# A change to a kernel

A Trainium2 kernel in Tile. Each change is traced through the code before it is run; then its result is given, and at the end why.

## The inputs

From the reference program:

~~~python
kernel_name = 'mk_gnn_preln_d1_gnn_r8_98e71b'
_drawn_inputs = setup_inputs
def setup_inputs(seed: int=0):
    np.random.seed(seed)
    _w = jnp.asarray
    def _rec_inputs():
        import jax
        import jax.numpy as jnp
        _gk = jax.random.key(seed)
        x = -0.0005121 + 1.001 * jax.random.normal(jax.random.fold_in(_gk, 1), (12500, 64), jnp.float32)
        _s = jax.random.randint(jax.random.fold_in(_gk, 2), (100000,), 0, 12500, jnp.int32)
        _d = jax.random.randint(jax.random.fold_in(_gk, 3), (100000,), 0, 12500, jnp.int32)
        _loop = jnp.arange(12500, dtype=jnp.int32)
        src = jnp.concatenate([_s, _d, _loop])
        dst = jnp.concatenate([_d, _s, _loop])
        _o = jnp.argsort(dst, stable=True)
        src = src[_o]
        dst = dst[_o]
        edge_weight1 = jax.random.uniform(jax.random.fold_in(_gk, 12), (212500, 1), jnp.float32, 0.0, 0.999999)
        return (x, src, dst, edge_weight1)
    x, src, dst, edge_weight1 = _rec_inputs()
    def _L0_gnn_setup():
        import jax, jax.numpy as jnp
        import numpy as np
        N_NODES = 6250
        N_EDGES = 100000
        NODE_NF = 64
        HIDDEN_NF = 128
        def _linear_params(key, fan_in, fan_out):
            kw, kb = jax.random.split(key)
            bound = 1.0 / np.sqrt(fan_in)
            W = jax.random.uniform(kw, (fan_in, fan_out), minval=-bound, maxval=bound, dtype=jnp.float32)
            b = jax.random.uniform(kb, (fan_out,), minval=-bound, maxval=bound, dtype=jnp.float32)
            return (W, b)
        key = jax.random.key(seed)
        ks = jax.random.split(key, 8)
        h = jax.random.normal(ks[0], (N_NODES, NODE_NF), dtype=jnp.float32)
        row = jax.random.randint(ks[1], (N_EDGES,), 0, N_NODES)
        col = jax.random.randint(ks[2], (N_EDGES,), 0, N_NODES)
        dist = jax.random.uniform(ks[3], (N_EDGES, 1), dtype=jnp.float32)
        eW1, eb1 = _linear_params(ks[4], 2 * NODE_NF + 1, HIDDEN_NF)
        eW2, eb2 = _linear_params(ks[5], HIDDEN_NF, HIDDEN_NF)
        nW1, nb1 = _linear_params(ks[6], HIDDEN_NF + NODE_NF, HIDDEN_NF)
        nW2, nb2 = _linear_params(ks[7], HIDDEN_NF, NODE_NF)
        return {'h': h, 'row': row, 'col': col, 'dist': dist, 'eW1': eW1, 'eb1': eb1, 'eW2': eW2, 'eb2': eb2, 'nW1': nW1, 'nb1': nb1, 'nW2': nW2, 'nb2': nb2}
    _L0_gnn_all = _L0_gnn_setup()
    _L0_gnn_in = {k: v for k, v in _L0_gnn_all.items() if k in ('eW1', 'eb1', 'eW2', 'eb2', 'nW1', 'nb1', 'nW2', 'nb2')}
    del _L0_gnn_all
    return {'x': x, 'src': src, 'dst': dst, 'edge_weight1': edge_weight1, 'L0_gnn_eW1': _L0_gnn_in['eW1'], 'L0_gnn_eb1': _L0_gnn_in['eb1'], 'L0_gnn_eW2': _L0_gnn_in['eW2'], 'L0_gnn_eb2': _L0_gnn_in['eb2'], 'L0_gnn_nW1': _L0_gnn_in['nW1'], 'L0_gnn_nb1': _L0_gnn_in['nb1'], 'L0_gnn_nW2': _L0_gnn_in['nW2'], 'L0_gnn_nb2': _L0_gnn_in['nb2']}
def setup_inputs(seed=0):
    import zlib
    import numpy as np
    out = dict(_drawn_inputs(seed))
    spreads = {}
    factors = {'edge_weight1': 43.543, 'L0_gnn_eb1': 2.706, 'L0_gnn_nb1': 4.602}
    for name, (base, spread) in spreads.items():
        noise = np.random.default_rng([zlib.crc32(name.encode()), seed]).standard_normal(out[name].shape)
        drawn = base * np.exp(spread * noise) if base else spread * noise
        out[name] = jnp.asarray(drawn.astype(out[name].dtype))
    for name, factor in factors.items():
        out[name] = (out[name] * factor).astype(out[name].dtype)
    return out
~~~

## The kernel

This version passes the check below. Parts that the changes do not touch are left out, as marked.

~~~python
import itertools
from contextlib import ExitStack
import concourse.bass as bass
import concourse.tile as tile
from concourse import mybir
from concourse._compat import with_exitstack
from concourse.masks import make_identity
F32 = mybir.dt.float32
F32R = mybir.dt.float32r
F16 = mybir.dt.float16
BF16 = mybir.dt.bfloat16
I32 = mybir.dt.int32
AF = mybir.ActivationFunctionType
OP = mybir.AluOpType
AX = mybir.AxisListType
PSUM = bass.MemoryType.PSUM
DRAM = bass.MemoryType.DRAM
P = 128
L = 125
WL = 60
STEP = 25
SPAN = 3 * STEP + WL
FEW = 12
HB = 64
BLK = 1024
HALF = BLK // 2
TB = BLK // P
PAIR = 2 * BLK
G = 4
# ... lines 30 to 33 left out
ENDS = [P * sum(n for n, _, _ in LEVELS[: w + 1]) for w in range(len(LEVELS))]
SURE = [end - spare for end, (_, _, spare) in zip(ENDS, LEVELS)]
ROWS = ENDS[-1]
# ... lines 37 to 41 left out
def rows_of(ap, parts):
    return bass.AP(tensor=ap.tensor, offset=ap.offset, ap=[[0, parts], [1, ap.shape[-1]]])
def halves(ap):
    return ap.bitcast(F32R)
@with_exitstack
def tile_gnn(ctx: ExitStack, tc: tile.TileContext, x, src, dst, ew, eW1, eb1, eW2, eb2, nW1, nb1, nW2, nb2, out):
    nc = tc.nc
    N, D = x.shape
    H = eW2.shape[0]
    E = src.shape[0]
    assert D == 64 and H == P and N % L == 0
    NB = N // L
    assert NB % G == 0 and NB <= P
    NP = -(-E // PAIR)
    LAST = E - (NP - 1) * PAIR
    PAD = PAIR - LAST
    assert LEVELS[-1][1] == -(-E // BLK) and PAD < BLK and PAD % FEW == 0 and (-PAD) % HALF >= FEW
    const = ctx.enter_context(tc.tile_pool(name="const", bufs=1))
    dram = ctx.enter_context(tc.tile_pool(name="dram", bufs=1, space=DRAM))
    q = dram.tile([(NB * CAP + 1) * P, W], F32, name="q")
    zeros = const.tile([ZP, P * G * W // ZP], F32, name="zeros")
    nc.gpsimd.memset(zeros, 0.0)
    quads = q[: NB * ROWS, :].rearrange("(b s) w -> b (s w)", s=G * ROWS)
    fills = [
        (w, B, r)
        for w, (_, _, spare) in enumerate(LEVELS)
        for r in range(SURE[w], ENDS[w], P)
        for B in range(0, NB // G, ZB)
    ]
    ready_at = {w: FILL0 + FILL_EACH * i + FILL_LATE for i, (w, _, _) in enumerate(fills)}
    filled = {w: [] for w in ready_at}
    def fill(w, B, r):
        part = quads[B : B + ZB, r * G * W : min(r + P, ENDS[w]) * G * W].rearrange("b (r n) -> r b n", r=ZP)
        i = nc.scalar.dma_start(part, zeros[:, None, : part.shape[-1]].to_broadcast(list(part.shape))).ins
        for group in ("rows", "loads"):
            tc.declare_no_dep(i, group=group, reason="rows of ranks that lie before the empty slots")
        tc.add_to_no_dep_group(f"fills{w}", i)
        filled[w].append(i.name)
    def rows16(dma, to, of):
        for part in (slice(0, 112), slice(112, L)):
            dma(to[part], of[part])
# ... lines 83 to 88 stand in the diff
    nc.vector.tensor_copy(identb, ident)
    part_i = const.tile([P, 1], I32, name="part_i")
    nc.gpsimd.iota(part_i, pattern=[[0, 1]], base=0, channel_multiplier=1)
    part = const.tile([P, 1], F32, name="part")
    nc.vector.tensor_copy(part, part_i)
    part1 = const.tile([P, 1], F32, name="part1")
    nc.vector.tensor_scalar(part1, part, 1.0, None, op0=OP.add)
    nodes_i = const.tile([P, L], I32, name="nodes_i")
    nc.gpsimd.iota(nodes_i, pattern=[[1, L]], base=1, channel_multiplier=0)
    nodes1 = const.tile([P, L], F32, name="nodes1")
    nc.vector.tensor_copy(nodes1, nodes_i)
    diff = const.tile([P, P], I32, name="diff")
    nc.gpsimd.iota(diff, pattern=[[1, P]], base=0, channel_multiplier=-1)
    w1 = const.tile([P, 2, H], F32, name="w1")
    w1n = const.tile([P, H], F32, name="w1n")
# ... lines 104 to 120 stand in the diff
    nc.vector.scalar_tensor_tensor(same, plus, -float(HB), part, op0=OP.mult, op1=OP.add)
    nc.vector.tensor_scalar(plus, same, float(WL + 2), None, op0=OP.is_equal)
    nc.vector.scalar_tensor_tensor(same, plus, -1e6, same, op0=OP.mult, op1=OP.add)
# ... lines 124 to 131 stand in the diff
    nc.vector.tensor_scalar(since, diff, 0.5, float(G), op0=OP.is_lt, op1=OP.mult)
    earlier = const.tile([P, TB, TB], BF16, name="earlier")
    nc.vector.memset(earlier, 0.0)
    for j in range(1, TB):
# ... lines 136 to 141 stand in the diff
    tb = dram.tile([P * NB, 2 * H], F32, name="tb")
    ews = dram.tile([2, NP, 2, 2, HALF], F32, name="ews")
    rowsD = const.tile([NP, 2, 2, HALF], BF16, name="rowsD")
    tb0 = dram.tile([P * NE, 2 * H], F32, name="tb0")
    ta_buckets, tb_buckets = (t.rearrange("(l b) f -> l b f", b=NB) for t in (ta, tb))
    def product(s, hr, ps, tag, to):
        abs_ = []
        for a in range(2):
            half = slice(a * D, (a + 1) * D)
            ab = ps.tile([P, G // 2, H], F32, name="ab", tag=tag)
            for i in range(G // 2):
                nc.tensor.matmul(ab[:, i], hr[half, i, :], w1[half, s, :], start=True, stop=True)
            abs_.append(ab)
        to = to.rearrange("l (i a) k h -> l a k i h", a=2)
        for a in range(2):
            nc.scalar.copy(halves(to[:, a, 0]), abs_[a])
# ... lines 158 to 211 stand in the diff
    wk = ctx.enter_context(tc.tile_pool(name="wk", bufs=2))
    cnt = ctx.enter_context(tc.tile_pool(name="cnt", bufs=1))
    qsp = ctx.enter_context(tc.tile_pool(name="qs", bufs=8))
    top = ctx.enter_context(tc.tile_pool(name="to", bufs=6))
    with ExitStack() as work:
        mm = work.enter_context(tc.tile_pool(name="mm", bufs=4, space=PSUM))
        p2p = work.enter_context(tc.tile_pool(name="p2", bufs=2, space=PSUM))
        sgp = work.enter_context(tc.tile_pool(name="sg", bufs=1, space=PSUM))
        work.enter_context(
            tc.manual_schedule(
                engines={mybir.EngineType.PE, mybir.EngineType.DVE, mybir.EngineType.Activation, mybir.EngineType.SP}
            )
        )
        misc = sgp.tile([P, 2 * NB + L], F32, name="misc")
        upto, numbers, spots = misc[:, :NB], misc[:, NB : 2 * NB], misc[:, 2 * NB :]
        nc.tensor.matmul(upto, before, none, start=True, stop=True)
        nc.vector.tensor_scalar(numbers, nodes1[:, :NB], -1.0, None, op0=OP.add)
        nc.vector.tensor_copy(spots, nodes1)
        zone = const.tile([P, NB], F32, name="zone")
        nc.vector.tensor_scalar(zone, nodes1[:, :NB], -(0.5 + G / 2), 1.0 / G, op0=OP.add, op1=OP.mult)
        nc.vector.tensor_scalar(zone, zone, float(3 * 2**22), None, op0=OP.add)
        nc.vector.tensor_scalar(zone, zone, -float(3 * 2**22), None, op0=OP.add)
        nc.vector.scalar_tensor_tensor(zone, zone, float(ROWS * G - G), numbers, op0=OP.mult, op1=OP.add)
        nc.vector.tensor_copy(upto, zone)
        blk, lists, ranked, summed = {}, {}, {}, {}
        nblocks = -(-E // BLK)
        needed = [min(w for w, (_, end, _) in enumerate(LEVELS) if s < end) for s in range(nblocks)]
        def load_rows(s):
            if s < nblocks:
                p, g = s // 2, s % 2
                if g == 0:
                    for a in range(2):
                        at = a * HB + WL
                        nc.sync.dma_start(extras[p % 2][at : at + 2], ews[:, p, :, a])
        def spread(s):
            if s < nblocks:
                p, g = s // 2, s % 2
                bc = mm.tile([P, HALF], F32, name="bc", tag="mm")
                for a in range(2):
                    of = identb[:NP, p : p + 1].to_broadcast([NP, HB])
                    nc.tensor.matmul(bc[a * HB : (a + 1) * HB], of, rowsD[:, a, g], start=True, stop=True)
                lists[s] = bc
        def load(s):
            if s < nblocks:
                p, g = s // 2, s % 2
                win = wins[p % NW]
                table, end = (tb0, NE * P) if s < EARLY else (tb, NB * P)
                assert s < EARLY or len(done_b) == NB // G
                if g == 0:
                    at = nc.sync.value_load(base_i[:, p : p + 1], min_val=0, max_val=end - SPAN)
                    for a in range(2):
                        rows = table[bass.ds(at, SPAN), :]
                        of = [[2 * H, WL], [4 * STEP * H, 2], [1, 2 * H]]
                        of = bass.AP(tensor=rows.tensor, offset=rows.offset + 2 * a * STEP * H, ap=of)
                        nc.sync.dma_start(win[a * HB : a * HB + WL, :, a].rearrange("p g k h -> p g (k h)"), of)
                blk[s] = [win[:, g], ld.tile([P, HALF], F32, name="pick")]
            load_rows(s + 1)
        def count(s):
            if s >= nblocks:
                return
            win, pick = blk[s]
# ... lines 273 to 313 left out
            to = top.tile([P, TB], I32, name="to")
# ... lines 315 to 319 left out
        def counted(s):
# ... lines 321 to 327 left out
            for limit, op in limits:
                u = wk.tile([1, NB + 1], F32, name="u")
                nc.vector.tensor_tensor(u[:, :NB], upto[:1], zone[:1], op=OP.subtract)
                nc.vector.tensor_scalar(u[:, :NB], u[:, :NB], float(G * limit), None, op0=op)
                nc.vector.tensor_reduce(u[:, NB:], u[:, :NB], AX.X, OP.max)
                nc.vector.tensor_tensor(bad[:1, 1:2], bad[:1, 1:2], u[:, NB:], op=OP.add)
            if closed and LEVELS[needed[s]][2]:
                nc.vector.scalar_tensor_tensor(upto, zone, float(G * ENDS[needed[s]]), upto, op0=OP.add, op1=OP.max)
        def send(s):
            p, g = s // 2, s % 2
            win, pick = blk.pop(s)
            n = min(BLK, E - s * BLK)
            nt = -(-n // P)
            two = [2 if G + t < nt else 1 for t in range(min(G, nt))]
            to = ranked.pop(s)
            places = locE[:, g * TB : (g + 1) * TB, p].rearrange("p (a i t) -> p i t a", a=2, i=2)
            for i in range(2):
                mine = [(t, k) for t, k in enumerate(two) if t // 2 == i]
                qp = mm.tile([P, 2, 2, H], F32, name="qp", tag="mm")
                for t, k in mine:
                    for v in range(2):
                        nc.tensor.matmul(
                            qp[:, t % 2, :k],
                            halves(pick[:, t * P : (t + 1) * P]),
                            halves(win[:, :k, v]),
# ... lines 353 to 356 left out
                same = [(slice(0, 2), 2)] if mine == [(2 * i, 2), (2 * i + 1, 2)] else [
                    (slice(t % 2, t % 2 + 1), k) for t, k in mine
                ]
                for ts, k in same:
                    nc.scalar.copy(qs[:, ts, :k, :H], qp[:, ts, :k, :])
                for ts, k in same:
                    at = places[:, i, ts, :k]
                    nc.scalar.copy(qs[:, ts, :k, H:], at[:, :, :, None].to_broadcast(list(at.shape) + [W - H]))
                for a in range(2):
                    for t in range(2 * i, 2 * i + 2):
# ... lines 367 to 370 left out
                        ins = nc.gpsimd.indirect_dma_start(
                            out=q[:],
                            out_offset=bass.IndirectOffsetOnAxis(ap=to[:k, j : j + 1], axis=0),
                            in_=qs[:k, t % 2, a, :],
                            in_offset=None,
                        ).ins
                        tc.declare_no_dep(ins, group="rows", reason="each edge has a row of its own")
                        tc.declare_no_dep(ins, group="loads", reason="loaded ranks were full before")
                        for w in filled:
                            if s < ready_at[w]:
                                tc.declare_no_dep(ins, group=f"fills{w}", reason="ranks before the empty slots")
                            for zeroed in filled[w] if s >= ready_at[w] else []:
                                tc.add_manual_dep(ins, zeroed, AFTER)
                        tc.add_to_no_dep_group("rows", ins)
                        tc.add_to_no_dep_group(f"rows{needed[s]}", ins)
# ... lines 386 to 391 stand in the diff
                i, rest = divmod(s - FILL0, FILL_EACH)
                if rest == 0 and 0 <= i < len(fills):
                    fill(*fills[i])
# ... lines 395 to 400 stand in the diff
                    pending[needed[s]] -= 1
                    yield
        batches = [(w, B, n) for w, (n, _, _) in enumerate(LEVELS) for B in range(NB // G)]
        steps = [(w, B, n, g) for w, B, n in batches for g in range(n)]
        PIECES = 1 + TB // G
        pending = [needed.count(w) for w in range(len(LEVELS))]
        batch, st = {}, {}
        most = max(n for _, _, n in batches)
        def fetch(i):
            if i >= len(batches):
                return
            c, B, n = batches[i]
            assert not any(pending[: c + 1])
            at = B * G * ROWS + G * (ENDS[c] - n * P)
            qt = ld2.tile([P, G * most, W], F32, name="qt")
            ins = nc.sync.dma_start(
                qt[:, : G * n, :].rearrange("p j w -> p (j w)"),
                q[at : at + G * n * P, :].rearrange("(p j) w -> p (j w)", p=P),
# ... lines 419 to 423 left out
            batch[c, B] = [qt, None, None]
            if c == len(LEVELS) - 1:
                node_in[B] = nodes_in(B, ndp[0])
        def fetch_a(i):
            if i >= len(batches):
                return
            c, B, n = batches[i]
            while B not in done_a:
                next(feed)
            a = lda.tile([P, G, 2 * H], F32, name="a")
            nc.sync.dma_start(a, ta_buckets[:, B * G : B * G + G])
            batch[c, B][1] = a
        def of(k):
            c, B, n, g = steps[k]
            return batch[c, B], [((g * G + t) % n * G + (g * G + t) // n, (g * G + t) // n) for t in range(G)]
        def s_turn(k):
            tops = st[k]["one"].rearrange("p g l -> p (g l)").bitcast(BF16)
            lr = mm.tile([L, G, P], F32, name="lr", tag="mm")
            for t in range(G):
                nc.tensor.matmul(lr[:, t, :], tops[:, 2 * t * L + 1 : 2 * (t + 1) * L : 2], identb, start=True, stop=True)
            st[k]["lr"] = lr
        def s_one_t(k):
            oneT = wk.tile([L, G, P], F32, name="oneT")
            nc.scalar.copy(halves(oneT), st[k].pop("lr"))
            st[k]["oneT"] = oneT
        def s_pt(k):
            (qt, a, _), tiles = of(k)
            oneT = st[k].pop("oneT")
            pt = mm.tile([P, G, P], F32, name="pt", tag="mm")
            for t, (j, _) in enumerate(tiles):
                nc.tensor.matmul(
                    pt[:, t, :], qt[:, j, :H], ident, is_transpose=True, start=t == 0, stop=False, skip_group_check=True
                )
            for b, same in itertools.groupby(range(G), lambda t: tiles[t][1]):
                same = list(same)
                cols = slice(same[0], same[-1] + 1)
# ... lines 460 to 471 left out
            c, B, n, g = steps[k]
# ... lines 473 to 475 left out
        def s_one(k):
            (qt, _, _), tiles = of(k)
            c, B, n, g = steps[k]
            wide = [P, G // n, n, L]
            loc = qt[:, : G * n, H : H + 1].rearrange("p (j b) w -> p b j w", b=G)
            one = ones_.tile([P, G, L], F32, name="one")
# ... lines 482 to 492 left out
        def s_p2(k):
            e1, p2 = st[k].pop("e1"), st[k].pop("p2")
            for t in range(G):
                nc.tensor.matmul(
                    p2[:, t, :], e1[:, t, :], w2, start=False, stop=t == G - 1, skip_group_check=True
                )
            e2 = wk.tile([P, G, H], F32, name="e2")
            nc.scalar.activation(e2, p2, AF.Silu)
            st[k]["e2"] = e2
        def s_seg(k):
            c, B, n, g = steps[k]
            item, tiles = of(k)
            if g == 0:
                item[2] = sgp.tile([P, G, L], F32, name="seg")
            e2, one = st[k].pop("e2"), st[k].pop("one")
            for t, (j, b) in enumerate(tiles):
                nc.tensor.matmul(item[2][:, b, :], e2[:, t, :], one[:, t, :], start=j < G, stop=j >= G * (n - 1))
        def s_add(k):
            c, B, n, g = steps[k]
            if g < n - 1:
                return
            v = aggT[:, B * G : B * G + G, :]
            seg = batch.pop((c, B))[2]
            if c == 0:
                nc.vector.tensor_copy(v, seg)
            else:
                nc.vector.tensor_tensor(v, v, seg, op=OP.add)
            if c == len(LEVELS) - 1:
                tails.append(nodes(B, *node_in.pop(B), mm, ndp[1], "mm"))
# ... lines 522 to 526 left out
        def norm(xs, n):
            xs = xs[:, :n, :]
            wide = [P, n, D]
            mean = fp.tile([P, NE], F32, name="mean")[:, :n]
            nc.vector.tensor_reduce(mean, xs, AX.X, OP.add)
            nc.vector.tensor_scalar(mean, mean, 1.0 / D, None, op0=OP.mult)
            cen = fp1.tile([P, NE, D], F32, name="cen")[:, :n]
            nc.vector.tensor_tensor(cen, xs, mean[:, :, None].to_broadcast(wide), op=OP.subtract)
            nc.scalar.activation(xs, cen, AF.Square)
            yield
            var = fp.tile([P, NE], F32, name="var")[:, :n]
            nc.vector.tensor_reduce(var, xs, AX.X, OP.add)
            nc.vector.tensor_scalar(var, var, 1.0 / D, EPS, op0=OP.mult, op1=OP.add)
            nc.scalar.activation(var, var, AF.Sqrt)
            yield
            nc.vector.reciprocal(var, var)
            nc.vector.scalar_tensor_tensor(xs, cen, 0.0, var[:, :, None].to_broadcast(wide), op0=OP.max, op1=OP.mult)
            yield
        def turned(xs, g):
            ht = mm.tile([P, G // 2, P], F32, name="ht", tag="mm")
            for i in range(G // 2):
                nc.tensor.transpose(
                    ht[:, i, :], xs[:, g + 2 * i : g + 2 * i + 2, :].rearrange("p j d -> p (j d)"), ident
                )
            hr = fp.tile([P, G // 2, P], F32, name="hr")
            nc.scalar.copy(hr, ht)
            return hr
        def first_rows(g):
            hr = turned(x0, g)
            yield
# ... lines 557 to 563 stand in the diff
        def loaded(b0, n, xs):
            for part_ in (slice(0, 112), slice(112, L)):
                nc.sync.dma_start(xs[part_, :n, :], x_rows[part_, b0 : b0 + n, :])
            yield
        def normed(b0, n, xs):
            yield from norm(xs, n)
            yield
            ready.add(b0)
        def products(b0, g, xs):
            assert b0 in ready
            b = b0 + g
            hr = turned(xs, g)
# ... lines 576 to 582 stand in the diff
            got = fp.tile([P, G, 2, H], F32, name="got", tag="rows")
            yield from product(1, hr, mm, "mm", got)
            yield
            nc.sync.dma_start(tb_buckets[:, b : b + G, :], got.rearrange("p g k h -> p g (k h)"))
            done_b.append(b // G)
            yield
        def turns(todo, width):
            todo, doing = [x if type(x) is tuple else (None, x) for x in todo], []
            while todo or doing:
                if todo and len(doing) < width and (todo[0][0] is None or todo[0][0] in ready):
                    doing.append(todo.pop(0)[1])
                for d in list(doing):
                    if next(d, 0) == 0:
                        doing.remove(d)
                    else:
                        yield
        def destinations():
            lim = lp.tile([NP, 1], F32, name="lim")
            nc.vector.tensor_scalar(lim, part[:NP], EARLY / 2 - 0.5, float((NB - NE) * P), op0=OP.is_gt, op1=OP.mult)
            nc.vector.tensor_scalar(lim, lim, float(NE * P - SPAN), None, op0=OP.add)
            nc.scalar.copy(f, dstR)
            yield
            nc.vector.tensor_scalar(lo[:, 0:1], fv[:, 0, 0:1], lim, None, op0=OP.min)
            lot = mm.tile([1, NP], F32, name="lot", tag="mm")
            nc.tensor.transpose(lot, lo[:, 0:1], ident[:NP, :NP])
            for h in range(1, 4):
                nc.vector.tensor_scalar(lo[:, h : h + 1], lo[:, 0:1], float(h * STEP), None, op0=OP.add)
            yield
            nc.scalar.copy(base_i, lot)
            for g in range(2):
                nc.vector.tensor_tensor(
                    rowsD[:, :, g, :],
                    fv[:, 2 * g : 2 * g + 2, :],
# ... lines 616 to 622 stand in the diff
            yield
# ... lines 624 to 629 stand in the diff
                for k0 in range(h * TB, (h + 1) * TB, 4):
                    tr = mm.tile([P, 4, NP], F32, name="tr", tag="mm")
                    for k in range(4):
                        nc.tensor.transpose(tr[:, k, :], v[:, (k0 + k) * P : (k0 + k + 1) * P], ident[:NP, :NP])
                    nc.scalar.add(to[:, k0 : k0 + 4, :], tr, 1.0 if to is locE else 0.0)
                    yield
        def edge_weights():
            nc.scalar.copy(halves(ewH), ewR)
            nc.gpsimd.tensor_tensor(ewR, ewR, ewH, op=OP.subtract)
            for i, v in enumerate((ewH, ewR)):
                nc.sync.dma_start(ews[i], v.rearrange("p (g a e) -> p g a e", g=2, a=2))
            yield
        def checks():
            ends = lp.tile([NP, 2, 4], F32, name="ends")
            for i, (op, sign, limit) in enumerate(((OP.max, 1.0, WL - 0.5), (OP.min, -1.0, 0.5))):
                nc.vector.tensor_reduce(ends[:, i, :], fv, AX.X, op)
                nc.vector.tensor_tensor(ends[:, i, :], ends[:, i, :], lo, op=OP.subtract)
                nc.vector.tensor_scalar(ends[:, i, :], ends[:, i, :], sign, limit, op0=OP.mult, op1=OP.is_gt)
                yield
            nc.vector.tensor_reduce(bad[:NP, 0:1], ends.rearrange("p i g -> p (i g)"), AX.X, OP.max)
            yield
        def groups():
            starts = list(range(0, NB, CH))
            size = lambda b0: min(CH, NB - b0)
            of = [(b0, size(b0), xss[i % len(xss)]) for i, b0 in enumerate(starts)]
            todo = [loaded(*of[0]), loaded(*of[1]), normed(*of[0])]
            for i, b0 in enumerate(starts):
                if i + 2 < len(starts):
                    todo.append((b0, loaded(*of[i + 2])))
                todo += [(b0, products(b0, g, of[i][2])) for g in range(0, size(b0), G)]
                if i + 1 < len(starts):
# ... lines 661 to 706 stand in the diff
                for _ in range(4):
                    next(feed, None)
        aggp = ctx.enter_context(tc.tile_pool(name="aggp", bufs=1))
        aggT = aggp.tile([P, NB, L], F32, name="aggT")
        b2f = aggp.tile([P, G, H], F32, name="b2f")
        eb2r = b2f[0:1, 0, :]
        for t in range(G):
            nc.sync.dma_start(b2f[0:1, t, :], rows_of(eb2, 1))
        for _ in range(2):
            p2 = p2p.tile([P, G, H], F32, name="p2")
            nc.tensor.matmul(p2, ones, b2f[0:1], start=True, stop=True)
            nc.scalar.copy(b2f, p2)
        ld2 = work.enter_context(tc.tile_pool(name="ld2", bufs=NQ))
        lda = work.enter_context(tc.tile_pool(name="lda", bufs=NA))
        ones_ = work.enter_context(tc.tile_pool(name="ones", bufs=NO))
# ... lines 722 to 726 left out
        for done in range(1, goal_of(0) + 1):
            next(pieces)
            for _ in range(3):
# ... lines 730 to 740 left out
        at = 0
        for k in range(first, len(steps) + 2):
            for s in turn:
                if s is None:
                    while len(marks) > 1 and at >= marks[1][0]:
                        marks.pop(0)
                    if len(marks) > 1:
                        (t0, n0), (t1, n1) = marks[:2]
                        goal = n0 + (n1 - n0) * (at + 1 - t0) / (t1 - t0)
# ... lines 750 to 752 left out
                    at += 1
                    for _ in range(2):
                        if not ndp and next(feed, 0) == 0:
                            feeding.close()
                            for name, bufs in (("nd_in", NQ + 2), ("nd", 2)):
                                ndp.append(work.enter_context(tc.tile_pool(name=name, bufs=bufs, side="right")))
                    if tails and next(tails[0], 0) == 0:
                        tails.pop(0)
                else:
                    f, ahead = s
                    if 0 <= k + ahead < len(steps):
                        f(k + ahead)
# ... lines 765 to 779 stand in the diff
        with tc.tile_pool(name="fin", bufs=2) as fin, tc.tile_pool(name="fps", bufs=4, space=PSUM) as fps:
            for B in range(NB // G):
                for _ in nodes(B, *nodes_in(B, fin), fps, fin, "fps"):
                    pass
def general_sums(tc, N, E, NB, H, src, dst, ew, ta, tb, aggT, w1d_row, eb1, w2, ident, ones, eb2r, part):
    nc = tc.nc
    NR = -(-(N + P) // P)
    ET = E // P
    with ExitStack() as ctx:
        gd = ctx.enter_context(tc.tile_pool(name="gd", bufs=1, space=DRAM))
        gc = ctx.enter_context(tc.tile_pool(name="gc", bufs=1))
        gw = ctx.enter_context(tc.tile_pool(name="gw", bufs=1))
        gp = ctx.enter_context(tc.tile_pool(name="gp", bufs=1, space=PSUM))
        sums = gd.tile([NR * P, H], F32, name="sums")
        w1d = gc.tile([P, H], F32, name="w1d")
        nc.sync.dma_start(w1d, rows_of(w1d_row, P))
        eb1b = gc.tile([P, H], F32, name="eb1b")
        nc.sync.dma_start(eb1b, rows_of(eb1, P))
# ... lines 798 to 802 left out
        diff = gc.tile([P, P], I32, name="diff")
        nc.gpsimd.iota(diff, pattern=[[1, P]], base=0, channel_multiplier=-1)
        before = gc.tile([P, P], F32, name="before")
        nc.vector.tensor_scalar(before, diff, 0.0, None, op0=OP.is_lt)
        spare = gc.tile([P, 1], F32, name="spare")
        nc.vector.tensor_scalar(spare, part, float(N), None, op0=OP.add)
        def tile_of(at, n):
            col = lambda v: v[bass.ds(at, n)].rearrange("(p o) -> p o", o=1)
            si = gw.tile([P, 1], I32, name="si")
            nc.sync.dma_start(si[:n], col(src))
            di = gw.tile([P, 1], I32, name="di")
            nc.sync.dma_start(di[:n], col(dst))
            w = gw.tile([P, 1], F32, name="w")
            nc.sync.dma_start(w[:n], ew[bass.ds(at, n), :])
            pre = gw.tile([P, H], F32, name="gpre")
            nc.vector.tensor_scalar(pre[:n], w1d[:n], w[:n], None, op0=OP.mult)
            nc.vector.tensor_tensor(pre[:n], pre[:n], eb1b[:n], op=OP.add)
            for k, (idx, table) in enumerate(((si, ta[:]), (di, tb[:]))):
                got = gw.tile([P, 2 * H], F32, name=f"got{k}")
                nc.gpsimd.indirect_dma_start(
# ... lines 823 to 825 left out
                    in_offset=bass.IndirectOffsetOnAxis(ap=idx[:n, :], axis=0),
                )
                nc.vector.tensor_tensor(got[:n, :H], got[:n, :H], got[:n, H:], op=OP.add)
                nc.vector.tensor_tensor(pre[:n], pre[:n], got[:n, :H], op=OP.add)
            sf = gw.tile([P, 1], F32, name="gsf")
            nc.vector.tensor_copy(sf[:n], si[:n])
            srow = gp.tile([P, P], F32, name="srow")
            nc.tensor.transpose(srow[:n, :n], sf[:n].to_broadcast([n, n]), ident[:n, :n])
            same = gw.tile([P, P], F32, name="same")
            nc.vector.tensor_tensor(same[:n, :n], srow[:n, :n], sf[:n].to_broadcast([n, n]), op=OP.is_equal)
# ... lines 836 to 839 left out
            to = gw.tile([P, 1], F32, name="gto")
# ... lines 841 to 853 left out
            ps = gp.tile([P, H], F32, name="gps")
            nc.tensor.matmul(ps[:n], same[:n, :n], e2[:n], start=True, stop=True)
            add = gw.tile([P, H], F32, name="gadd")
# ... lines 857 to 868 left out
        for b in range(NB):
            sb = gw.tile([L, H], F32, name="sb")
# ... lines 871 to 898 left out
~~~

## The check

Each version is built for the chip and then run in the instruction-level simulator with its race detector on. The run must end, and the outputs must be finite and agree with the reference within bounds. A version can fail by a data race, a semaphore race, a deadlock, NaN or inf, wrong values, a read of memory that it has not written, or a refusal by the build. The simulator fills memory that was never written with NaN and refuses most reads of bytes that still belong to an earlier tile. Tile gives a tile its slot at its first write; tiles of one tag take their slots in the order in which the code first writes them, while other ready work may be reordered; a deadlock over slots is found when the kernel is built.

## Change 1, to the kernel above

~~~diff
--- before.py
+++ after.py
@@ -83,6 +83,36 @@
     CH = 12
     NE, EARLY = 16, 30
     x_rows = x.rearrange("(l b) d -> l b d", b=NB)
+    feeding, listing = ExitStack(), ExitStack()
+    fp = feeding.enter_context(tc.tile_pool(name="fp", bufs=3, side="right"))
+    fp1 = feeding.enter_context(tc.tile_pool(name="fp1", bufs=1, side="right"))
+    lp = listing.enter_context(tc.tile_pool(name="lists", bufs=1, side="right"))
+    xss = [fp1.tile([P, CH, D], F32, name=f"xs{i}") for i in range(3)]
+    x0 = lp.tile([P, NE, D], F32, name="x0")
+    srcR = lp.tile([NP, PAIR], I32, name="srcR")
+    dstR = lp.tile([NP, PAIR], I32, name="dstR")
+    f, sf, t = (lp.tile([NP, PAIR], F32, name=n) for n in ("f", "sf", "t"))
+    fv = f.rearrange("p (g e) -> p g e", e=HALF)
+    lo = lp.tile([NP, 4], F32, name="lo")
+    ewR, ewH = (lp.tile([NP, PAIR], F32, name=n) for n in ("ewR", "ewH"))
+    nc.vector.memset(srcR[96:NP, LAST:], N)
+    nc.vector.memset(ewR[96:NP, LAST:], 0.0)
+    ones = const.tile([1, P], F32, name="ones")
+    nc.vector.memset(ones, 1.0)
+    warm = const.tile([1, 1], F32, name="warm")
+    nc.scalar.activation(warm, ones[:, 0:1], AF.Sqrt)
+    nc.sync.dma_start(x0, x[: NE * P, :].rearrange("(p j) d -> p j d", j=NE))
+    vec = lambda v, lo_, n, m: bass.AP(tensor=v.tensor, offset=v.offset + lo_, ap=[[m, n], [1, m]])
+    for to, v in ((srcR, src), (dstR, dst), (ewR, ew)):
+        for p0, p1 in ((0, 96), (96, NP - 1)):
+            nc.sync.dma_start(to[p0:p1, :], vec(v, p0 * PAIR, p1 - p0, PAIR))
+        nc.sync.dma_start(to[NP - 1 : NP, :LAST], vec(v, (NP - 1) * PAIR, 1, LAST))
+    last = bass.AP(tensor=dst.tensor, offset=dst.offset + E - FEW, ap=[[PAD, 1], [0, PAD // FEW], [1, FEW]])
+    nc.scalar.dma_start(dstR[NP - 1 : NP, LAST:].rearrange("p (r e) -> p r e", e=FEW), last)
+    three = const.tile([3, H], F32, name="three")
+    three2 = const.tile([3, 2, H], F32, name="three2")
+    nc.scalar.dma_start(three[0:2, :], rows_of(eW1[2 * D : 2 * D + 1, :], 2))
+    nc.scalar.dma_start(three[2:3, :], rows_of(eb1, 1))
     ident = const.tile([P, P], F32, name="ident")
     make_identity(nc, ident)
     identb = const.tile([P, P], BF16, name="identb")
@@ -104,17 +134,6 @@
     for a in range(2):
         half = slice(a * D, (a + 1) * D)
         nc.gpsimd.dma_start(w1[half, :, :], eW1[: 2 * D, :].rearrange("(s k) f -> k s f", s=2))
-        nc.gpsimd.dma_start(w1n[half, :], nW1[:D, :])
-    w2 = const.tile([P, H], F32, name="w2")
-    nc.gpsimd.dma_start(w2, eW2)
-    w1g = const.tile([P, H], F32, name="w1g")
-    nc.gpsimd.dma_start(w1g, nW1[D:, :])
-    w2n = const.tile([P, D], F32, name="w2n")
-    nc.gpsimd.dma_start(w2n, nW2)
-    nb1c = const.tile([P, 1], F32, name="nb1c")
-    nc.gpsimd.dma_start(nb1c, bass.AP(tensor=nb1.tensor, offset=nb1.offset, ap=[[1, P], [1, 1]]))
-    nb2b = const.tile([P, D], F32, name="nb2b")
-    nc.gpsimd.dma_start(nb2b, rows_of(nb2, P))
     same = const.tile([P, 1], F32, name="same")
     plus = const.tile([P, 1], F32, name="plus")
     nc.vector.tensor_scalar(plus, part, HB - 0.5, None, op0=OP.is_gt)
@@ -124,8 +143,6 @@
     extras = [const.tile([P, 2, HALF], F32, name=f"extra{i}") for i in range(2)]
     for extra in extras:
         nc.vector.tensor_copy(extra, plus[:, :, None].to_broadcast([P, 2, HALF]))
-    ones = const.tile([1, P], F32, name="ones")
-    nc.vector.memset(ones, 1.0)
     before = const.tile([P, P], BF16, name="before")
     nc.vector.tensor_scalar(before, diff, 0.5, float(G), op0=OP.is_gt, op1=OP.mult)
     since = const.tile([P, P], BF16, name="since")
@@ -136,6 +153,7 @@
         nc.vector.memset(earlier[:, j, :j], float(G))
     none = const.tile([P, NB], BF16, name="none")
     nc.vector.memset(none, 0.0)
+    flag_i = const.tile([1, 1], I32, name="flag_i")
     bad = const.tile([P, 2], F32, name="bad")
     nc.vector.memset(bad, 0.0)
     ta = dram.tile([P * NB, 2 * H], F32, name="ta")
@@ -158,54 +176,59 @@
         yield
         for a in range(2):
             nc.vector.tensor_tensor(to[:, a, 1], abs_[a], to[:, a, 0], op=OP.subtract)
-    hd = dram.tile([P, NB // 2, P], F32, name="hd")
+    own = dram.tile([P, NB // G, G * L], F32, name="own")
     bkt = const.tile([P, 2 * TB, NP], BF16, name="bkt")
     locE = const.tile([P, 2 * TB, NP], BF16, name="locE")
     base_i = const.tile([1, NP], I32, name="base_i")
     NW = 3
     wins = [const.tile([P, 2, 2, 2, H], F32, name=f"win{i}") for i in range(NW)]
-    three = const.tile([3, H], F32, name="three")
-    three2 = const.tile([3, 2, H], F32, name="three2")
-    nc.gpsimd.dma_start(three[0:2, :], rows_of(eW1[2 * D : 2 * D + 1, :], 2))
-    nc.gpsimd.dma_start(three[2:3, :], rows_of(eb1, 1))
     for win in wins:
         nc.vector.memset(win, 0.0)
-    def last_rows_of_wins():
-        nc.vector.tensor_copy(halves(three2[:, 0, :]), three)
-        nc.vector.tensor_tensor(three2[:, 1, :], three, three2[:, 0, :], op=OP.subtract)
-        for win in wins:
-            for a in range(2):
-                at = a * HB + WL
-                for g in range(2):
-                    nc.gpsimd.dma_start(win[at : at + 3, g, a], three2)
+    nc.vector.tensor_copy(halves(three2[:, 0, :]), three)
+    nc.vector.tensor_tensor(three2[:, 1, :], three, three2[:, 0, :], op=OP.subtract)
+    for win in wins:
+        for a in range(2):
+            at = a * HB + WL
+            for g in range(2):
+                nc.gpsimd.dma_start(win[at : at + 3, g, a], three2)
+    for xs in xss:
+        nc.gpsimd.memset(xs, 0.0)
+    w2 = const.tile([P, H], F32, name="w2")
+    nc.gpsimd.dma_start(w2, eW2)
+    w1g = const.tile([P, H], F32, name="w1g")
+    nc.gpsimd.dma_start(w1g, nW1[D:, :])
+    w2n = const.tile([P, D], F32, name="w2n")
+    nc.gpsimd.dma_start(w2n, nW2)
+    nb1c = const.tile([P, 1], F32, name="nb1c")
+    nc.gpsimd.dma_start(nb1c, bass.AP(tensor=nb1.tensor, offset=nb1.offset, ap=[[1, P], [1, 1]]))
+    nb2b = const.tile([P, D], F32, name="nb2b")
+    nc.gpsimd.dma_start(nb2b, rows_of(nb2, P))
+    for a in range(2):
+        nc.gpsimd.dma_start(w1n[a * D : (a + 1) * D, :], nW1[:D, :])
     out_rows = out.rearrange("(l b) d -> l b d", b=NB)
     def nodes_in(B, sb):
         b = B * G
         xr = sb.tile([L, G, D], F32, name="xr")
         rows16(nc.sync.dma_start, xr, x_rows[:, b : b + G, :])
         nc.gpsimd.tensor_tensor(xr, xr, nb2b[:L, None, :].to_broadcast([L, G, D]), op=OP.add)
-        hr = sb.tile([P, G // 2, P], F32, name="hrn")
-        nc.sync.dma_start(hr, hd[:, b // 2 : b // 2 + G // 2, :])
-        return xr, hr
-    def nodes(B, xr, hr, ps, sb, tag):
+        zo = sb.tile([P, G * L], F32, name="zo")
+        nc.sync.dma_start(zo, own[:, B, :])
+        return xr, zo
+    def nodes(B, xr, zo, ps, sb, tag):
         b = B * G
-        zs = sb.tile([P, 2, G // 2, L], F32, name="zs")
-        z = [ps.tile([P, G // 2, L], F32, name="z", tag=tag) for _ in range(2)]
-        for a in range(2):
-            nc.tensor.matmul(z[a], w1g, aggT[:, b + a : b + G : 2, :], start=True, stop=False)
-        for a in range(2):
-            half = slice(a * D, (a + 1) * D)
-            nc.tensor.matmul(z[a], w1n[half, :], hr[half, :, :L], start=False, stop=True)
-        for a in range(2):
-            nc.scalar.activation(zs[:, a], z[a], AF.Silu, bias=nb1c)
+        z = ps.tile([P, G * L], F32, name="z", tag=tag)
+        nc.tensor.matmul(z, w1g, aggT[:, b : b + G, :].rearrange("p t l -> p (t l)"), start=True, stop=True)
+        nc.vector.tensor_tensor(zo, z, zo, op=OP.add)
+        zs = sb.tile([P, G, L], F32, name="zs")
+        nc.scalar.activation(zs.rearrange("p t l -> p (t l)"), zo, AF.Silu, bias=nb1c)
+        yield
         yield
         o = ps.tile([L, G, D], F32, name="o", tag=tag)
         for t in range(G):
-            nc.tensor.matmul(o[:, t, :], zs[:, t % 2, t // 2, :], w2n, start=True, stop=True)
+            nc.tensor.matmul(o[:, t, :], zs[:, t, :], w2n, start=True, stop=True)
         yield
         os_ = sb.tile([L, G, D], F32, name="os")
         nc.vector.tensor_tensor(os_, o, xr, op=OP.add)
-        yield
         rows16(nc.sync.dma_start, out_rows[:, b : b + G, :], os_)
     NQ, NA, NO = 4, 3, 5
     ld = ctx.enter_context(tc.tile_pool(name="ld", bufs=3))
@@ -386,6 +409,14 @@
                         last_rows[s] = ins
                 yield
         last_rows = {}
+        def flagged():
+            s = wk.tile([P, 1], F32, name="s")
+            nc.vector.tensor_tensor(s, bad[:, 0:1], bad[:, 1:2], op=OP.add)
+            turned_ = mm.tile([1, P], F32, name="turned", tag="mm")
+            nc.tensor.transpose(turned_, s, ident)
+            m = wk.tile([1, 1], F32, name="m")
+            nc.vector.tensor_reduce(m, turned_, AX.X, OP.max)
+            nc.vector.tensor_copy(flag_i, m)
         def send_all(s0, s1):
             for s in range(s0, s1):
                 load(s + 2)
@@ -395,6 +426,7 @@
                 for j, _ in enumerate(itertools.zip_longest(send(s), count(s + 1))):
                     if s + 1 == nblocks and j == 1:
                         counted(s)
+                        flagged()
                     pending[needed[s]] -= j == PIECES - 1
                     yield
                 if s + 1 == nblocks:
@@ -557,7 +589,7 @@
             got = fp.tile([P, G, 2, H], F32, name="got", tag="rows")
             yield from product(1, hr, mm, "mm", got)
             yield
-            nc.scalar.dma_start(
+            nc.sync.dma_start(
                 tb0.rearrange("(p j) f -> p j f", j=NE)[:, g : g + G, :], got.rearrange("p g k h -> p g (k h)")
             )
             yield
@@ -576,7 +608,14 @@
             yield
             rows_a = fp.tile([P, G, 2, H], F32, name="rows_a", tag="rows")
             yield from product(0, hr, mm, "mm", rows_a)
-            nc.sync.dma_start(hd[:, b // 2 : (b + G) // 2, :], hr)
+            zos = fp1.tile([P, G // 2, 2, L], F32, name="zos")
+            zo = [mm.tile([P, G // 2, L], F32, name="zo", tag="mm") for _ in range(2)]
+            for a in range(2):
+                half = slice(a * D, (a + 1) * D)
+                nc.tensor.matmul(zo[a], w1n[half, :], hr[half, :, :L], start=True, stop=True)
+            for a in range(2):
+                nc.scalar.copy(zos[:, :, a], zo[a])
+            nc.sync.dma_start(own[:, b // G, :], zos.rearrange("p i a l -> p (i a l)"))
             yield
             nc.sync.dma_start(ta_buckets[:, b : b + G, :], rows_a.rearrange("p g k h -> p g (k h)"))
             done_a.append(b // G)
@@ -616,7 +655,7 @@
                     lo[:, 2 * g : 2 * g + 2, None].to_broadcast([NP, 2, HALF]),
                     op=OP.subtract,
                 )
-            yield
+                yield
         def sources(h):
             of = slice(h * BLK, (h + 1) * BLK)
             nc.scalar.copy(sf[:, of], srcR[:, of])
@@ -624,6 +663,7 @@
             nc.vector.tensor_scalar(t[:, of], sf[:, of], 0.5 - NB / 2, 1.0 / NB, op0=OP.add, op1=OP.mult)
             nc.vector.tensor_scalar(t[:, of], t[:, of], float(3 * 2**22), None, op0=OP.add)
             nc.vector.tensor_scalar(t[:, of], t[:, of], -float(3 * 2**22), None, op0=OP.add)
+            yield
             nc.vector.scalar_tensor_tensor(sf[:, of], t[:, of], -float(NB), sf[:, of], op0=OP.mult, op1=OP.add)
             yield
             for v, to in ((sf, bkt), (t, locE)):
@@ -661,46 +701,22 @@
                     todo.insert(len(todo) - size(b0) // G + 1, normed(*of[i + 1]))
             return todo
         done_a, done_b, ready = [], [], set()
-        feeding = ExitStack()
-        fp = feeding.enter_context(tc.tile_pool(name="fp", bufs=3, side="right"))
-        fp1 = feeding.enter_context(tc.tile_pool(name="fp1", bufs=1, side="right"))
-        xss = [fp1.tile([P, CH, D], F32, name=f"xs{i}") for i in range(3)]
-        for xs in xss:
-            nc.gpsimd.memset(xs, 0.0)
-        with tc.tile_pool(name="lists", bufs=1, side="right") as lp:
-            x0 = lp.tile([P, NE, D], F32, name="x0")
-            nc.sync.dma_start(x0, x[: NE * P, :].rearrange("(p j) d -> p j d", j=NE))
-            srcR = lp.tile([NP, PAIR], I32, name="srcR")
-            dstR = lp.tile([NP, PAIR], I32, name="dstR")
-            f, sf, t = (lp.tile([NP, PAIR], F32, name=n) for n in ("f", "sf", "t"))
-            fv = f.rearrange("p (g e) -> p g e", e=HALF)
-            lo = lp.tile([NP, 4], F32, name="lo")
-            ewR, ewH = (lp.tile([NP, PAIR], F32, name=n) for n in ("ewR", "ewH"))
-            nc.vector.memset(ewR[96:NP, LAST:], 0.0)
-            nc.vector.memset(srcR[96:NP, LAST:], N)
-            vec = lambda v, lo_, n, m: bass.AP(tensor=v.tensor, offset=v.offset + lo_, ap=[[m, n], [1, m]])
-            last = bass.AP(tensor=dst.tensor, offset=dst.offset + E - FEW, ap=[[PAD, 1], [0, PAD // FEW], [1, FEW]])
-            nc.scalar.dma_start(dstR[NP - 1 : NP, LAST:].rearrange("p (r e) -> p r e", e=FEW), last)
-            for to, v, queue in ((dstR, dst, nc.scalar), (srcR, src, nc.sync), (ewR, ew, nc.sync)):
-                queue.dma_start(to[NP - 1 : NP, :LAST], vec(v, (NP - 1) * PAIR, 1, LAST))
-                for p0, p1 in ((0, 96), (96, NP - 1)):
-                    queue.dma_start(to[p0:p1, :], vec(v, p0 * PAIR, p1 - p0, PAIR))
-            lists_, rows_ = destinations(), norm(x0, NE)
-            for part_ in (lists_, rows_, lists_, rows_, rows_, lists_):
+        with listing:
+            todo = groups()
+            for _ in range(2):
+                list(todo.pop(0))
+            lists_, rows_, src0, src1, weights = destinations(), norm(x0, NE), sources(0), sources(1), edge_weights()
+            made = [first_rows(g) for g in range(0, NE, G)]
+            order = [rows_, src0, rows_, src0, rows_, made[0], src0, lists_, made[0], src0, made[1], made[0], made[0]]
+            order += [src0, made[1], lists_, made[2], made[1], made[1], src0, lists_, made[2], weights, made[3], made[2], made[2]]
+            order += [src0, made[3], lists_, src1, made[3], made[3], src1, src1, src1, src1, src1, src1]
+            for part_ in order:
                 next(part_)
-            last_rows_of_wins()
-            todo = groups()
-            for _ in turns([sources(0), edge_weights()] + [first_rows(g) for g in range(0, NE, G)], 3):
-                pass
             load(0)
             load_rows(0)
             for _ in count(0):
                 pass
-            for _ in range(2):
-                list(todo.pop(0))
             load(1)
-            for _ in sources(1):
-                pass
             rest = turns(todo, 3)
             feed = itertools.chain(itertools.islice(rest, 48), checks(), rest)
             for _ in send_all(0, 2 * FIRST):
@@ -765,15 +781,6 @@
         for t in tails:
             for _ in t:
                 pass
-    flag_i = const.tile([1, 1], I32, name="flag_i")
-    with tc.tile_pool(name="fl", bufs=1) as fl, tc.tile_pool(name="flp", bufs=1, space=PSUM) as flp:
-        fp = flp.tile([1, P], F32, name="fp")
-        s = fl.tile([P, 1], F32, name="s")
-        nc.vector.tensor_tensor(s, bad[:, 0:1], bad[:, 1:2], op=OP.add)
-        nc.tensor.transpose(fp, s, ident)
-        m = fl.tile([1, 1], F32, name="m")
-        nc.vector.tensor_reduce(m, fp, AX.X, OP.max)
-        nc.vector.tensor_copy(flag_i, m)
     flag = nc.values_load(flag_i[0:1, 0:1], min_val=0, max_val=1000)
     with tc.If(flag > 0):
         general_sums(tc, N, E, NB, H, src, dst, ew, ta, tb, aggT, eW1[2 * D : 2 * D + 1, :], eb1, w2, ident, ones, eb2r, part)
~~~

### Trace

1. Hunks in order.
- H1: pools `fp`, `fp1`, `lp`, the list tiles and their loads move to the top, all on `nc.sync` except the `dstR` tail. `ones` moves up, `warm` is new, and the `three` loads go to `nc.scalar`.
- H2, H3: weight loads and `ones` leave their old place.
- H4: `flag_i` is declared earlier.
- H5: DRAM `hd` becomes `own` [128, 25, 500]. The `three2` and `win` writes are inlined, the weight loads return, and `nodes_in` and `nodes` are rewritten with one `z` of tag `tag`.
- H6, H7: `flagged()` (tags `s`, `m`, `mm`) is called after `counted(s)`.
- H8: the `tb0` store moves to `nc.sync`.
- H9: `products` adds `zos` (`fp1`, one slot), two `zo` tiles of tag `mm` and the `own` store.
- H10, H11: `destinations` yields inside the `g` loop, and `sources` gains a yield.
- H12: the explicit `order` list, and `todo.pop(0)` moves ahead of it.
- H13: the old flag block is removed.

2. Sizes. N = 12500, NB = 100, E = 212500, PAIR = 2048, NP = 104, LAST = 212500 − 210944 = 1556, PAD = 492.

3. H1 writers.
- The memsets cover rows 96..103, columns 1556 on, of `srcR` and `ewR`. The loads of rows 96..102 follow them in code order, so only row 103 keeps N and 0.0.
- `dstR` row 103 gets `:LAST` from sync and `LAST:` from scalar (41 × 12 = 492). These are disjoint and together complete.
- `ones` is written before `warm` reads it, and `three` rows 0..2 are written before the `three2` copy.
- `xss` are zeroed in H5, before `loaded`.
- The right-side pools open in the same order as before: `fp`, `fp1`, `lists`. `listing` closes first.

4. Does `order` call `next` more often than a generator yields? A bare `next(part_)` past the end would stop the build.
- `rows_`: 3 calls, and `norm` has 3 yields.
- `lists_`: 4 calls. The yields are one after the copy, one after `lo`, and two in the `g` loop, which makes 4. `rowsD` is complete for both `g`.
- `weights`: 1 call, 1 yield.
- `src0`: 7 calls. `src1`: 1 + 6 = 7. The printed yields are one new, one after `scalar_tensor_tensor`, and 2 tables × `range(h*8, h*8+8, 4)` = 4, which makes 6.
- The diff numbering resolves the difference. Hunk `-616,7` ends at old line 622, line 623 is the kernel's printed `yield`, and `-624` follows. That gives 7 yields.
- `made[g]`: 4 calls each. The yields are one after `turned`, one inside `product`, one after it and one after the store, so each `tb0` store is emitted on the fourth call.

5. Emission order within `order`.
- The third `rows_` call, which writes the normed `x0`, precedes `made[0]`.
- Tag `mm` has four slots. Each `ht` and `tr` is read in the segment that writes it.
- `lot` is written on the second `lists_` call and read on the third. Between them come `made[2]` (`ht`), `made[1]` call 3 (reads its two `ab`), `made[1]` call 4 and `src0` (`tr`).
- At `ht` the live tiles are `ab`, `ab`, `lot` and `ht`: four, which fits.
- `made[2]` call 2 holds two `ab` while `made[3]` takes `ht`: three.
- `made[3]` call 2 holds two while `src1` call 1 takes none.
- Tags `hr` and `rows` have three slots, with at most two live here. No slot cycle forms.

6. H9 layout.
- `turned` puts bucket g + 2i + a at partitions a·64.., index i.
- `zo[a]` [128, 2, 125] is `w1n[half].T @ hr[half, :, :L]`, 250 columns, within one bank.
- `zos[:, :, a]` flattened as `(i a l)` places bucket t = 2i + a at columns 125·t.
- `aggT[:, b:b+4, :]` as `(t l)` uses the same order, and `zs[:, t, :]` reads it back by t.
- First trip: b = 0 writes `own[:, 0]`. Middle: b = 48 writes 12. Last: b = 96 writes 24. All 25 blocks are written.
- The two matmuls use row tiles 0 and 64. The Trainium skill (PSUM — Partial Sum Buffer) warns that different row tiles must not use one bank at the same time, and `zo = [mm.tile(...) for _ in range(2)]` gives each its own tile.

7. Can the two new `mm` tiles per `products` deadlock? They are written and read by `nc.scalar.copy(zos...)` with no yield between. The `ab` of the same generator were read just before. A cycle needs four other `mm` tiles held across that point, with readers that wait for work behind the `zo` matmuls.
- With width 3, generators start at least one round apart. Across a yield a `products` holds only its two `ab`.
- Segments run: `ht`; `ab`; `zo`; `ta` store; `ab`; reads; `tb` store.
- When X is at its `zo` segment (index 2), the follower has not yet taken that round's step and holds no `ab`. A leader two segments ahead has just written two `ab`. That gives 2 + 2 = 4, before what the main loop holds.
- `lists[s] = bc` is an `mm` tile kept from `spread` to `count`. Those lines are left out, so the total at that point cannot be closed.
- `zos` has one slot, and its store is emitted in the same segment, so the next writer waits only on an earlier DMA.

8. Is `own` written before it is read? `nodes_in` runs at the last level using `ndp[0]`. `ndp` is filled only after `next(feed, 0) == 0`, so every `own` store is already emitted. Tile orders the load after the store through the DRAM tile.

9. `nodes`.
- `z` has 500 fp32 columns, 2000 bytes, in one bank, with `start=True, stop=True`.
- `tensor_tensor(zo, z, zo)` has one PSUM input, which the Trainium skill (PSUM — Partial Sum Buffer) allows for VectorE.
- `zo` is overwritten in place but is fresh from each `nodes_in`, so the fallback pass reloads `own`.
- The sum w1g·agg + w1n·h + `nb1c` is unchanged.
- `z` is released before the yields, and `o` is held over one yield as before.

10. `flagged()`. Are both columns of `bad` final?
- `bad[:1, 1:2]` is last added in `counted(s)`, emitted just before for s = 207. Whether the unprinted part of `count` writes `bad` later cannot be seen.
- `checks()` sits 48 steps into `feed`, which advances long before block 207.
- `bad` is zeroed on all 128 rows, so `s` is fully defined.
- `turned_` is read at once. The name `turned` as a tile name does not shadow the function.
- The removed block took only its pools `fl` and `flp` and no waits that others relied on.

11. Space. `zos` adds 2000 bytes in `fp1`. `zo` is 2000 bytes against 1024 for `hrn`, about 6 KB more over six `nd_in` slots. The `lists` pool now opens before the constants, but it was already open alongside them. The total cannot be formed from the printed lines.

12. Weighing. Generator counts match, the layouts agree, operands are legal and every new read has an earlier writer. No printed line forces a fault. The open risks are `mm` slot pressure (step 7) and space (step 11). The riskiest new access is the `own` load in `nodes_in`, closed by `if not ndp and next(feed, 0) == 0`. The version is expected to pass.

Verdict before the run: it passes the check (chance of passing: 70 in 100).

### Result

The version passed the check.

## Why change 1 passed

A near version failed with a data race:

~~~text
PsumBankConflict: PSUM bank conflict (core 0): PE WRITE(zo_537) and the earlier PE WRITE(zo_537) both use PSUM bank 3, partitions 0-31, and nothing orders them: the earlier instruction is PE instruction #88 and engine PE is only synchronized with PE instructions through #83. PSUM collision: two Tensor Engine matmuls from different row tiles (stationary operands at SBUF partitions 0 and 64, tiling mode 64x128) write the same PSUM bank quadrant (partitions 0-127 and 0-127) without ordering. The PE array runs different row tiles of one tiling mode concurrently; on trn2 this is NRT error 1004 (PSUM_COLLISION) at 4 or more fp32 columns per matmul and silently wrong sums at 1-2 columns.
[cut]
~~~

From that version to this one:

~~~diff
--- before.py
+++ after.py
@@ -609,10 +609,11 @@
             rows_a = fp.tile([P, G, 2, H], F32, name="rows_a", tag="rows")
             yield from product(0, hr, mm, "mm", rows_a)
-            zo = mm.tile([P, 2, G // 2, L], F32, name="zo", tag="mm")
+            zos = fp1.tile([P, G // 2, 2, L], F32, name="zos")
+            zo = [mm.tile([P, G // 2, L], F32, name="zo", tag="mm") for _ in range(2)]
             for a in range(2):
                 half = slice(a * D, (a + 1) * D)
-                nc.tensor.matmul(zo[:, a], w1n[half, :], hr[half, :, :L], start=True, stop=True)
-            zos = fp1.tile([P, G // 2, 2, L], F32, name="zos")
-            nc.scalar.copy(zos.rearrange("p i a l -> p a i l"), zo)
+                nc.tensor.matmul(zo[a], w1n[half, :], hr[half, :, :L], start=True, stop=True)
+            for a in range(2):
+                nc.scalar.copy(zos[:, :, a], zo[a])
             nc.sync.dma_start(own[:, b // G, :], zos.rearrange("p i a l -> p (i a l)"))
             yield
~~~

The most fragile new lines were the two matmuls that `products` gains: `nc.tensor.matmul(zo[a], w1n[half, :], hr[half, :, :L], start=True, stop=True)`. Their stationary operands start at partitions 0 and 64, so they are different row tiles. The rule comes from the Trainium skill, "PSUM — Partial Sum Buffer": two TensorE writes from different row tiles must not use one bank at the same time, and software must keep them apart. The message states the same rule.

The near version allocated one tile, `zo = mm.tile([P, 2, G // 2, L], F32, name="zo", tag="mm")`. That is 2 × 2 × 125 = 500 fp32, or 2000 bytes, so both halves fit in one 2 KiB bank. The message names that pair: two PE writes of `zo_537` in bank 3, stationary operands at partitions 0 and 64, nothing ordering them. At 250 columns per matmul, both sources give error 1004 on trn2.

The passing line is `zo = [mm.tile([P, G // 2, L], F32, name="zo", tag="mm") for _ in range(2)]`: two live tiles, hence two banks. The old kernel's half-partition matmuls in `product` and `nodes` were protected the same way, with one `ab` or `z` tile per `a`. The cost is a second `mm` slot, which the build accepted. A chip run of this version: not run.

The trace in hindsight. The forecast was right. Step 6 decided it: it named row tiles 0 and 64 and the separate `zo` tiles, exactly what the near version lacked.

Step 7 is false in "A leader two segments ahead has just written two `ab`". Its list of segments is false too: no `yield` stands between `done_a.append(b // G)` and `yield from product(1, hr, mm, "mm", got)`, so the `ta` store and the second `ab` are one segment, index 3. The generator that has just written two `ab` is the leader one segment ahead; a leader two ahead has just read its pair. The count 2 + 2 = 4 stands.

The result settles `mm` slot pressure (7) and space (11). Steps 7, 8 and 10 leaned on left-out lines.

To carry over. When a change adds matmuls whose operands are slices starting at different partitions, such as 0 and 64, check that each writes its own PSUM tile. Disjoint columns of one tile that fits a single bank still collide when such matmuls, from different row tiles of one tiling mode, write the same bank quadrant without ordering.
